# A change to a kernel

A Trainium2 kernel in Tile. Each change is traced through the code before it is run; then its result is given, and at the end why.

## The inputs

From the reference program:

~~~python
kernel_name = 'mk_gnn_ffn_d1_gnn_r32_d85fd0'
~~~

The reference program's inputs, by name, type and shape:

~~~text
x: float32 [625, 512]
src: int32 [10625]
dst: int32 [10625]
edge_type_8: int32 [10625]
L0_gnn_W_self: float32 [512, 512]
L0_gnn_b_self: float32 [512]
L0_gnn_W_rel: float32 [16, 512, 512]
L0_gnn_b_rel: float32 [16, 512]
L0_ffn_router_w: float32 [16, 512]
L0_ffn_gate_w: float32 [16, 512, 1024]
L0_ffn_up_w: float32 [16, 512, 1024]
L0_ffn_down_w: float32 [16, 1024, 512]
~~~

## The kernel

This version passes the check below. Parts that the changes do not touch are left out, as marked.

~~~python
from contextlib import ExitStack
from itertools import chain
import concourse.bass as bass
import concourse.tile as tile
from concourse import mybir
from concourse.bass import ds, ts
from concourse._compat import with_exitstack
F32 = mybir.dt.float32
BF16 = mybir.dt.bfloat16
F16 = mybir.dt.float16
I32 = mybir.dt.int32
U32 = mybir.dt.uint32
AF = mybir.ActivationFunctionType
ALU = mybir.AluOpType
AX = mybir.AxisListType
ET = mybir.EngineType
P = 128
N = 625
NT = 5
NP = NT * P
E = 10625
EC = 84
EP = EC * P
D = 512
KD = D // P
R = 8
NX = 16
F = 1024
KF = F // P
EPS = 1e-5
NCH = EC + NT - 1
HP = P // 2
SMALL, WIDE = 5, 9
ORDER = [14, 0, 5, 6, 1, 7, 8, 2, 9, 10, 3, 11, 12, 13, 4]
SCOL = WIDE + 1
NBS = SCOL + 1 + SMALL
NOV = (2 * N) // P + SMALL
NB = NBS + NOV
SG = 6
CG = 4
AWAY = 4096.0
@with_exitstack
def kernel_body(
    ctx: ExitStack,
    tc: tile.TileContext,
# ... lines 46 to 58 left out
):
    nc = tc.nc
    PSUM = bass.MemoryType.PSUM
    dram = ctx.enter_context(tc.tile_pool(name="dram", bufs=1, space=bass.MemoryType.DRAM))
    const = ctx.enter_context(tc.tile_pool(name="const", bufs=1))
    act = ctx.enter_context(tc.tile_pool(name="act", bufs=1))
    small = ctx.enter_context(tc.tile_pool(name="small", bufs=2))
    wts = ctx.enter_context(tc.tile_pool(name="wts", bufs=2))
    h_tab = [dram.tile([R * NP, D], F32, name=f"h_tab{d}") for d in range(2)]
    hn_rows = dram.tile([NP, D], F32, name="hn_rows")
    xs = act.tile([P, NT, D], F32, name="xs")
    for j in range(NT):
        nc.sync.dma_start(xs[:, j, :], x[ts(j, P), :])
    src_i = const.tile([P, EC], I32, name="src_i")
    dst_i = const.tile([P, EC], I32, name="dst_i")
    rel_i = const.tile([P, EC], I32, name="rel_i")
# ... lines 75 to 77 left out
    rw = const.tile([P, KD, NX], F32, name="rw")
    nc.scalar.dma_start(rw, router_w.rearrange("(k p) e -> p k e", p=P))
    diff = const.tile([P, P], I32, name="diff")
    nc.gpsimd.iota(diff, pattern=[[1, P]], base=0, channel_multiplier=-1)
    ident = const.tile([P, P], F32, name="ident")
    nc.vector.tensor_scalar(ident, diff, 0.0, None, op0=ALU.is_equal)
    before = const.tile([P, P], BF16, name="before")
    nc.vector.tensor_scalar(before, diff, 0.0, None, op0=ALU.is_gt)
    ones = const.tile([P, P], BF16, name="ones")
    nc.vector.memset(ones, 1.0)
    count_i = const.tile([P, P], I32, name="count_i")
    nc.gpsimd.iota(count_i, pattern=[[1, P]], base=0, channel_multiplier=0)
    count_f = const.tile([P, P], F32, name="count_f")
    nc.vector.tensor_copy(count_f, count_i)
    count_h = const.tile([P, P], F16, name="count_h")
    nc.vector.tensor_copy(count_h, count_i)
    zeros = const.tile([P, D], F32, name="zeros")
    nc.vector.memset(zeros, 0.0)
    def layernorm(o):
        mv = small.tile([P, NT, 2], F32, name="mv")
        for j in range(NT):
            st = small.tile([P, 6], F32, name="st")
            nc.vector.bn_stats(st, xs[:, j, :])
            nc.vector.bn_aggr(mv[:, j, :], st)
        var = small.tile([P, NT], F32, name="var")
        nc.vector.tensor_scalar(var, mv[:, :, 1], EPS, None, op0=ALU.add)
        root = small.tile([P, NT], F32, name="root")
        nc.scalar.activation(root, var, AF.Sqrt)
        r0 = small.tile([P, NT], F32, name="r0")
        nc.vector.reciprocal(r0, root)
        t0 = small.tile([P, NT], F32, name="t0")
# ... lines 109 to 111 left out
        r1 = small.tile([P, NT], F32, name="r1")
        nc.vector.tensor_tensor(r1, r0, t0, ALU.mult)
        for j in range(NT):
            nc.vector.tensor_scalar(
                o[:, j, :], xs[:, j, :], mv[:, j, 0:1], r1[:, j : j + 1],
                op0=ALU.subtract, op1=ALU.mult,
            )
    def load_expert(e):
        wg = wts.tile([P, KD, F], F32, name="wg")
        wu = wts.tile([P, KD, F], F32, name="wu")
        wd = wts.tile([P, KF, D], F32, name="wd")
        for t, w in ((wg, gate_w), (wu, up_w), (wd, down_w)):
            s = w[e] if isinstance(e, int) else w[ds(e, 1)].rearrange("o k f -> (o k) f")
            nc.sync.dma_start(t, s.rearrange("(k p) f -> p k f", p=P))
        return wg, wu, wd
    agg = act.tile([P, NT * D], F32, name="agg")
    with ExitStack() as gnn:
        gw = gnn.enter_context(tc.tile_pool(name="gw", bufs=2))
        gact = gnn.enter_context(tc.tile_pool(name="gact", bufs=1))
        gsort = gnn.enter_context(tc.tile_pool(name="gsort", bufs=2))
        goh = gnn.enter_context(tc.tile_pool(name="goh", bufs=3))
        gin = gnn.enter_context(tc.tile_pool(name="gin", bufs=9))
        pt = gnn.enter_context(tc.tile_pool(name="pt", bufs=2, space=PSUM))
        ph = gnn.enter_context(tc.tile_pool(name="ph", bufs=3, space=PSUM))
        pm = gnn.enter_context(tc.tile_pool(name="pm", bufs=2, space=PSUM))
        pslot = gnn.enter_context(tc.tile_pool(name="pslot", bufs=1, space=PSUM))
        def load_w(w, b):
            wt = gw.tile([P, KD, D], F32, name="wt")
            nc.sync.dma_start(wt, w.rearrange("(k p) o -> p k o", p=P))
            bt = gw.tile([P, D], F32, name="bt")
            nc.sync.dma_start(bt, b[None, :].to_broadcast([P, D]))
            return wt, bt
        ws, bs = load_w(w_self, b_self)
        xn = agg.rearrange("p (j d) -> p j d", j=NT)
        layernorm(xn)
        xT = gact.tile([P, KD, NP], F32, name="xT")
        for j in range(NT):
            pT = pt.tile([P, KD, P], F32, name="pT")
            for k in range(KD):
                nc.tensor.transpose(pT[:, k, :], xn[:, j, ts(k, P)], ident)
            nc.scalar.copy(xT[:, :, ts(j, P)], pT)
        def linear(wt, j):
            o = ph.tile([P, D], F32, name="o")
            for k in range(KD):
                nc.tensor.matmul(o, xT[:, k, ts(j, P)], wt[:, k, :], start=(k == 0), stop=(k == KD - 1))
            return o
        for j in range(NT):
            nc.vector.tensor_tensor(agg[:, ts(j, D)], linear(ws, j), bs, ALU.add)
        def relation(d, r):
            wt, bt = load_w(w_rel[d * R + r], b_rel[d * R + r])
            for j in range(NT):
                hs = goh.tile([P, D], F32, name="hs", bufs=3)
                nc.vector.tensor_tensor(hs, linear(wt, j), bt, ALU.add)
                nc.scalar.dma_start(h_tab[d][r * NP + j * P : r * NP + (j + 1) * P, :], hs)
        def sort(d, found):
            key, other = (src_i, dst_i) if d == 0 else (dst_i, src_i)
            row = gsort.tile([P, EC], I32, name="row")
            nc.vector.scalar_tensor_tensor(row, rel_i, float(NP), other, op0=ALU.mult, op1=ALU.add)
            def bits(i, what, by, name, dtype=F32):
                t = gsort.tile([P, EC], I32, name="bits")
                nc.vector.tensor_scalar(t, i, by, None, op0=what)
                o = gsort.tile([P, EC], dtype, name=name)
                nc.vector.tensor_copy(o, t)
                return o
            bucket = bits(key, ALU.logical_shift_right, 7, "bucket")
            local = bits(key, ALU.bitwise_and, P - 1, "local")
            low3 = bits(row, ALU.bitwise_and, 7, "low3")
            vals = gsort.tile([P, EC, 2], F16, name="vals")
            hi = gsort.tile([P, EC], I32, name="bits")
# ... lines 181 to 185 left out
            hot = gsort.tile([P, NT, EC], F32, name="hot", bufs=1)
            upto = gsort.tile([P, NT, EC], F32, name="upto", bufs=1)
# ... lines 188 to 192 left out
            total = gsort.tile([P, NT], BF16, name="total")
            nc.vector.tensor_copy(total, upto[:, :, EC - 1])
            pc = pt.tile([P, 16], F32, name="pc", tag="pT")
            nc.tensor.matmul(pc[:, :NT], ones, total, start=True, stop=True)
            nc.tensor.matmul(pc[:, 8 : 8 + NT], before, total, start=True, stop=True)
            nch_i = gsort.tile([P, NT], I32, name="nch_i")
            nc.vector.tensor_scalar(nch_i, pc[:, :NT], float(P - 1), None, op0=ALU.add)
            nc.vector.tensor_scalar(nch_i, nch_i, 7, None, op0=ALU.logical_shift_right)
            nch = gsort.tile([P, NT], F32, name="nch")
            nc.vector.tensor_copy(nch, nch_i)
            ends = gsort.tile([P, NT], F32, name="ends")
            nc.vector.tensor_tensor_scan(ends, nch, zeros[:, :NT], 0.0, op0=ALU.add, op1=ALU.add)
            off = gsort.tile([P, NT], F32, name="off")
# ... lines 206 to 213 left out
            slot = gsort.tile([P, EC], F32, name="slot")
            nc.vector.tensor_reduce(slot, upto.rearrange("p j c -> p c j"), AX.X, ALU.add)
            slot_i = gsort.tile([P, EC], I32, name="slot_i")
# ... lines 217 to 219 left out
            cols = gsort.tile([P, NCH], F32, name="cols")
# ... lines 221 to 225 left out
            cols_i = gsort.tile([P, NCH], I32, name="cols_i")
            nc.vector.tensor_scalar(cols_i, cols, float(D), None, op0=ALU.mult)
            yield
            ps = pslot.tile([P, 2, NCH], F32, name="ps")
            for g in range(EC // SG):
                cs = ts(g, SG)
                at = gsort.tile([P, SG, P], F16, name="at")
# ... lines 233 to 238 left out
                oc = gsort.tile([P, SG, NCH], F16, name="oc")
# ... lines 240 to 245 left out
                val = gsort.tile([P, SG, 2, NCH], F16, name="val")
# ... lines 247 to 256 left out
            got = gsort.tile([P, 2, NCH], F32, name="got")
            nc.scalar.copy(got, ps)
            low_i = gsort.tile([P, NCH], I32, name="low_i")
            nc.vector.tensor_copy(low_i, got[:, 1, :])
            part = gsort.tile([P, NCH], I32, name="part")
            nc.vector.tensor_scalar(part, low_i, 7, None, op0=ALU.logical_shift_right)
            rows = gsort.tile([P, NCH], I32, name="rows")
# ... lines 264 to 266 left out
            node = gsort.tile([P, NCH], F32, name="node")
# ... lines 268 to 270 left out
        def collect(d, rows, node, cols_i):
            for c in range(NCH):
                g = gin.tile([P, D], F32, name="g")
                nc.gpsimd.indirect_dma_start(
                    out=g, out_offset=None, in_=h_tab[d],
                    in_offset=bass.IndirectOffsetOnAxis(ap=rows[:, c : c + 1], axis=0),
                )
                if c % CG == 0:
                    to = goh.tile([P, CG, P], F32, name="to")
                    nc.vector.tensor_tensor(
                        to,
                        count_f[:, None, :].to_broadcast([P, CG, P]),
                        node[:, c : c + CG, None].to_broadcast([P, CG, P]),
                        ALU.is_equal,
                    )
                m = pm.tile([P, D], F32, name="m")
                nc.tensor.matmul(m, to[:, c % CG, :], g, start=True, stop=True)
                col = nc.values_load(
                    cols_i[0:1, c : c + 1], engines=[ET.DVE], min_val=0, max_val=(NT - 1) * D,
                    skip_runtime_bounds_check_because="a sum of four comparisons, times 512",
                )
                dest = agg[:, ds(col, D)]
                nc.vector.tensor_tensor(dest, dest, m, ALU.add)
        found = ([], [])
        pieces = chain(sort(0, found[0]), sort(1, found[1]))
        next(pieces)
        for r in range(R):
            relation(0, r)
            for _ in range(4):
                next(pieces, None)
        for _ in pieces:
            pass
        collect(0, *found[0])
        for r in range(R):
            relation(1, r)
        collect(1, *found[1])
    with ExitStack() as moe:
        work = moe.enter_context(tc.tile_pool(name="work", bufs=2))
        ract = moe.enter_context(tc.tile_pool(name="ract", bufs=1))
        pg = moe.enter_context(tc.tile_pool(name="pg", bufs=4, space=PSUM))
        pr = moe.enter_context(tc.tile_pool(name="pr", bufs=2, space=PSUM))
        py = moe.enter_context(tc.tile_pool(name="py", bufs=2, space=PSUM))
        for j in range(NT):
            nc.vector.scalar_tensor_tensor(
                xs[:, j, :], agg[:, ts(j, D)], 0.0, xs[:, j, :], op0=ALU.max, op1=ALU.add
            )
        hn = ract.tile([P, NT, D], F32, name="hn")
        layernorm(hn)
        for j in range(NT):
            nc.scalar.dma_start(hn_rows[ts(j, P), :], hn[:, j, :])
            nc.scalar.dma_start(out[ts(j, P), :], xs[:, j, :])
        valid = ract.tile([P, 1], F32, name="valid")
        nc.vector.tensor_scalar(valid, diff[:, 0:1], float(-(N - (NT - 1) * P)), None, op0=ALU.is_gt)
        inval = ract.tile([P, 1], F32, name="inval")
        nc.vector.tensor_scalar(inval, valid, -1.0, None, op0=ALU.add)
        half = ract.tile([P, 1], F32, name="half")
        nc.vector.tensor_scalar(half, diff[:, 0:1], float(-HP), None, op0=ALU.is_le)
        told = ract.tile([P, NT, 2, 5], BF16, name="told")
        token_i = ract.tile([P, NT], I32, name="token_i")
        for j in range(NT):
            nc.vector.tensor_scalar(
                token_i[:, j : j + 1], diff[:, 0:1], -1.0, float(j * P + 1), op0=ALU.mult, op1=ALU.add
            )
        nc.vector.tensor_scalar(
            token_i[:, NT - 1 :], token_i[:, NT - 1 :], valid, None, op0=ALU.mult
        )
        bits = ract.tile([P, NT], I32, name="bits")
# ... lines 338 to 341 left out
        tie = ract.tile([P, NX], F32, name="tie")
        nc.vector.tensor_scalar(tie, count_f[:, :NX], 0.0, 65536.0, op0=ALU.is_equal, op1=ALU.mult)
        nc.vector.tensor_tensor(tie, tie, count_f[:, :NX], ALU.add)
        lg = ract.tile([P, NT, NX], F32, name="lg")
        top = ract.tile([P, NT, 8], F32, name="top")
        idx = ract.tile([P, NT, 8], U32, name="idx")
        for j in range(NT):
            pT = pr.tile([P, KD, P], F32, name="pT")
            for k in range(KD):
                nc.tensor.transpose(pT[:, k, :], hn[:, j, ts(k, P)], ident)
            hT = work.tile([P, KD, P], F32, name="hT", bufs=1)
            nc.scalar.copy(hT, pT)
            pl = py.tile([P, NX], F32, name="pl", tag="y")
            for k in range(KD):
                nc.tensor.matmul(pl, hT[:, k, :], rw[:, k, :], start=(k == 0), stop=(k == KD - 1))
            nc.vector.tensor_copy(lg[:, j, :], pl)
            nc.vector.max(top[:, j, :], lg[:, j, :])
            nc.vector.max_index(idx[:, j, :], top[:, j, :], lg[:, j, :])
        idx_f = ract.tile([P, NT, 2], F32, name="idx_f")
        nc.vector.tensor_copy(idx_f, idx[:, :, :2])
        nc.vector.tensor_scalar(
            idx_f[:, NT - 1], idx_f[:, NT - 1], valid, inval, op0=ALU.mult, op1=ALU.add
        )
        hot2 = ract.tile([P, NT, 2, NX], F32, name="hot2")
        nc.vector.tensor_tensor(
            hot2.rearrange("p j i e -> p (j i) e"),
            count_f[:, None, :NX].to_broadcast([P, 2 * NT, NX]),
            idx_f.rearrange("p j i -> p (j i)")[:, :, None].to_broadcast([P, 2 * NT, NX]),
            ALU.is_equal,
        )
        mask = ract.tile([P, NT, NX], BF16, name="mask")
        nc.vector.tensor_tensor(mask, hot2[:, :, 0], hot2[:, :, 1], ALU.add)
        place = py.tile([P, NT + 1, NX], F32, name="place", tag="y")
        nc.tensor.matmul(place[:, 0, :], before, mask[:, 0, :], start=True, stop=True)
        for j in range(1, NT + 1):
            for i in range(j):
                nc.tensor.matmul(
                    place[:, j, :], ones, mask[:, i, :], start=(i == 0), stop=(j == NT and i == NT - 1)
                )
            if j < NT:
                nc.tensor.matmul(place[:, j, :], before, mask[:, j, :], start=False, stop=True)
        low = ract.tile([P, NT], F32, name="low")
        nc.vector.tensor_tensor(low, top[:, :, 1], top[:, :, 0], ALU.subtract)
        ex = ract.tile([P, NT], F32, name="ex")
        nc.scalar.activation(ex, low, AF.Exp)
        den = ract.tile([P, NT], F32, name="den")
        nc.vector.tensor_scalar(den, ex, 1.0, None, op0=ALU.add)
        wt2 = ract.tile([P, NT, 2], F32, name="wt2")
        nc.vector.reciprocal(wt2[:, :, 0], den)
        nc.vector.tensor_tensor(wt2[:, :, 1], ex, wt2[:, :, 0], ALU.mult)
        nc.vector.tensor_scalar(wt2[:, NT - 1], wt2[:, NT - 1], valid, None, op0=ALU.mult)
        nc.vector.tensor_copy(told[:, :, :, 2], wt2)
        nc.vector.tensor_tensor(wt2, wt2, told[:, :, :, 2], ALU.subtract)
        nc.vector.tensor_copy(told[:, :, :, 3], wt2)
        nc.vector.tensor_tensor(told[:, :, :, 4], wt2, told[:, :, :, 3], ALU.subtract)
        def read(who, nb):
            token = ract.tile([P, nb], F32, name=f"token{nb}")
            nc.vector.scalar_tensor_tensor(
                token, who[:, :, 0], 8.0, who[:, :, 1], op0=ALU.mult, op1=ALU.add
            )
            get = ract.tile([P, nb], I32, name=f"get{nb}")
            nc.vector.tensor_scalar(get, token, -1.0, 0.0, op0=ALU.add, op1=ALU.max)
            weight = ract.tile([P, nb], F32, name=f"weight{nb}")
            nc.vector.tensor_tensor(weight, who[:, :, 2], who[:, :, 3], ALU.add)
            nc.vector.tensor_tensor(weight, weight, who[:, :, 4], ALU.add)
            away = ract.tile([P, nb], F32, name=f"away{nb}")
            nc.vector.tensor_scalar(away, token, 0.0, AWAY, op0=ALU.is_equal, op1=ALU.mult)
            add = ract.tile([P, nb], I32, name=f"add{nb}")
            nc.vector.scalar_tensor_tensor(add, token, -1.0, away, op0=ALU.add, op1=ALU.add)
            return token, get, weight, away, add
        at0 = ract.tile([P, NT, P], BF16, name="at0")
        nc.vector.tensor_tensor(
            at0,
            count_f[:, None, :].to_broadcast([P, NT, P]),
            place[:, :NT, 0:1].to_broadcast([P, NT, P]),
            ALU.is_equal,
        )
        val0 = ract.tile([P, 2 * NT, 5], BF16, name="val0")
        nc.vector.tensor_tensor(
            val0,
            told.rearrange("p j i q -> p (j i) q"),
            hot2.rearrange("p j i e -> p (j i) e")[:, :, 0:1].to_broadcast([P, 2 * NT, 5]),
            ALU.mult,
        )
        pw0 = py.tile([P, 1, 5], F32, name="pw0", tag="y")
        for c in range(2 * NT):
            nc.tensor.matmul(
                pw0[:, 0, :], at0[:, c // 2, :], val0[:, c, :], start=(c == 0), stop=(c == 2 * NT - 1)
            )
        who0 = ract.tile([P, 1, 5], F32, name="who0")
        nc.vector.tensor_copy(who0, pw0)
        _, get0, weight0, _, add0 = read(who0, 1)
        def fetch(get, n=P):
            xb = work.tile([P, D], F32, name="xb", bufs=4)
            nc.gpsimd.indirect_dma_start(
                out=xb[:n], out_offset=None, in_=hn_rows,
                in_offset=bass.IndirectOffsetOnAxis(ap=get[:n], axis=0),
            )
            return xb
        xb0 = fetch(get0)
        def turned(xb, n):
            pT = pr.tile([P, KD, P], F32, name="pT")
            for k in range(KD):
                nc.tensor.transpose(pT[:, k, :n], xb[:n, ts(k, P)], ident[:n, :n])
            xbT = work.tile([P, KD, P], F32, name="xbT")
            nc.vector.tensor_copy(xbT[:, :, :n], pT[:, :, :n])
            return xbT
        def gated(hid, a, u):
            sil = work.tile([P, D], F32, name="sil")
            nc.scalar.activation(sil, a, AF.Silu)
            nc.vector.tensor_tensor(hid, sil, u, ALU.mult)
        def gate_up(wg, wu, xb):
            xbT = turned(xb, P)
            hid = work.tile([P, F], F32, name="hid")
            for f in range(F // D):
                a = pg.tile([P, D], F32, name="a", tag="gu")
                u = pg.tile([P, D], F32, name="u", tag="gu")
                for o, w in ((a, wg), (u, wu)):
                    for k in range(KD):
                        mm = nc.tensor.matmul(
                            o, xbT[:, k, :], w[:, k, ts(f, D)], start=(k == 0), stop=(k == KD - 1)
                        )
                gated(hid[:, ts(f, D)], a, u)
                if f == 0:
                    first_half = mm.ins
            return hid, first_half
        def down(wd, hid, weight, add):
            hidT = work.tile([P, KF, P], F32, name="hidT")
            for f in range(F // D):
                pT = pr.tile([P, KD, P], F32, name="pT")
                for k in range(KD):
                    nc.tensor.transpose(pT[:, k, :], hid[:, ts(f * KD + k, P)], ident)
                nc.scalar.copy(hidT[:, ts(f, KD), :], pT)
            y = py.tile([P, D], F32, name="y")
            for k in range(KF):
                nc.tensor.matmul(y, hidT[:, k, :], wd[:, k, :], start=(k == 0), stop=(k == KF - 1))
            ys = work.tile([P, D], F32, name="ys")
            nc.vector.tensor_scalar(ys, y, weight, None, op0=ALU.mult)
            nc.gpsimd.indirect_dma_start(
                out=out, in_=ys, in_offset=None,
                out_offset=bass.IndirectOffsetOnAxis(ap=add, axis=0),
                bounds_check=NP - 1, oob_is_err=False, compute_op=ALU.add,
            )
        def gate_up64(wg, wu, xb):
            xbT = turned(xb, HP)
            hid = work.tile([P, F], F32, name="hid")
            a = pg.tile([P, D], F32, name="a", tag="gu")
            u = pg.tile([P, D], F32, name="u", tag="gu")
            for o, w in ((a, wg), (u, wu)):
                for k in range(KD):
                    for f in range(F // D):
                        nc.tensor.matmul(
                            o[ts(f, HP), :], xbT[:, k, :HP], w[:, k, ts(f, D)],
                            start=(k == 0), stop=(k == KD - 1),
                        )
            gated(hid[:, :D], a, u)
            return hid, None
        def down64(wd, hid, weight, add):
            hidT = work.tile([P, KF, P], F32, name="hidT")
            pT = pr.tile([P, KD, P], F32, name="pT")
            for k in range(KD):
                nc.tensor.transpose(pT[:, k, :], hid[:, ts(k, P)], ident)
            nc.scalar.copy(hidT[:, :KD, :], pT)
            y = py.tile([P, D], F32, name="y")
            for k in range(KF):
                f, c = k // KD, k % KD
                for h in range(2):
                    nc.tensor.matmul(
                        y[ts(h, HP), : D // 2], hidT[:, c, ts(f, HP)], wd[:, k, ts(h, D // 2)],
                        start=(k == 0), stop=(k == KF - 1),
                    )
            ys = work.tile([P, D], F32, name="ys")
            nc.vector.tensor_scalar(ys[:, : D // 2], y[:, : D // 2], weight, None, op0=ALU.mult)
            nc.gpsimd.indirect_dma_start(
                out=out.rearrange("n (h d) -> (n h) d", h=2), in_=ys[:, : D // 2], in_offset=None,
                out_offset=bass.IndirectOffsetOnAxis(ap=add, axis=0),
                bounds_check=2 * NP - 1, oob_is_err=False, compute_op=ALU.add,
            )
        wg, wu, wd = load_expert(0)
        hid, midst = gate_up(wg, wu, xb0)
        waiting = (down, wd, hid, weight0, add0)
        def row(name):
            return ract.tile([P, NX], F32, name=name)
        key = row("key")
        nc.vector.scalar_tensor_tensor(key, place[:, NT, :], float(NX), tie, op0=ALU.mult, op1=ALU.add)
        less = ract.tile([P, NX, NX], F32, name="less")
        nc.vector.tensor_tensor(
            less,
            key[:, None, :].to_broadcast([P, NX, NX]),
            key[:, :, None].to_broadcast([P, NX, NX]),
            ALU.is_lt,
        )
        rank = row("rank")
        nc.vector.tensor_reduce(rank, less, AX.X, ALU.add)
        turn = ract.tile([1, NX, NX], F32, name="turn")
        nc.vector.tensor_tensor(
            turn,
            rank[0:1, None, :].to_broadcast([1, NX, NX]),
            count_f[0:1, :NX, None].to_broadcast([1, NX, NX]),
            ALU.is_equal,
        )
        nc.vector.tensor_tensor(
            turn, turn, count_f[0:1, None, :NX].to_broadcast([1, NX, NX]), ALU.mult
        )
        whose_f = ract.tile([1, NX], F32, name="whose_f")
        nc.vector.tensor_reduce(whose_f, turn, AX.X, ALU.add)
        whose = ract.tile([1, NX], I32, name="whose")
        nc.vector.tensor_copy(whose, whose_f)
        few, cap, t = row("few"), row("cap"), row("t")
        nc.vector.tensor_scalar(few, rank, float(SMALL), None, op0=ALU.is_lt)
        nc.vector.tensor_scalar(cap, few, float(-HP), float(P), op0=ALU.mult, op1=ALU.add)
        nc.vector.tensor_scalar(t, rank, float(SMALL + WIDE), float(HP), op0=ALU.is_equal, op1=ALU.mult)
        nc.vector.tensor_tensor(cap, cap, t, ALU.add)
        start = row("start")
        nc.vector.tensor_scalar(start, rank, float(P), float(-SMALL * P), op0=ALU.mult, op1=ALU.add)
        nc.vector.scalar_tensor_tensor(
            start, few, float((SCOL + 1 + SMALL) * P), start, op0=ALU.mult, op1=ALU.add
# ... lines 559 to 563 left out
        over_i = ract.tile([P, NX], I32, name="over_i")
# ... lines 565 to 574 left out
        n_more = ract.tile([1, 1], I32, name="n_more")
        nc.vector.tensor_copy(n_more, ends[0:1, NX - 1 : NX])
        later = ract.tile([1, NOV, NX], F32, name="later")
# ... lines 578 to 583 left out
        owner = ract.tile([1, NOV], F32, name="owner")
        nc.vector.tensor_reduce(owner, later, AX.X, ALU.add)
        owner_i = ract.tile([1, NOV], I32, name="owner_i")
        nc.vector.tensor_scalar(owner_i, owner, float(NX - 1), None, op0=ALU.min)
        def each(v):
            return v[:, None, :].to_broadcast([P, NT, NX])
        slot = ract.tile([P, NT, NX], F32, name="slot")
# ... lines 591 to 594 left out
        pick = ract.tile([P, NT, 2, NX], F32, name="pick")
        for i in range(2):
            nc.vector.tensor_tensor(pick[:, :, i], hot2[:, :, i], slot, ALU.mult)
        slot_f = ract.tile([P, 2 * NT], F32, name="slot_f")
        nc.vector.tensor_reduce(slot_f, pick.rearrange("p j i e -> p (j i) e"), AX.X, ALU.add)
        slot_i = ract.tile([P, 2 * NT], I32, name="slot_i")
        nc.vector.tensor_copy(slot_i, slot_f)
        part = ract.tile([P, 2 * NT], I32, name="part")
        sides = []
        for q, (what, by) in enumerate(((ALU.bitwise_and, P - 1), (ALU.logical_shift_right, 7))):
            nc.vector.tensor_scalar(part, slot_i, by, None, op0=what)
            sides.append(ract.tile([P, 2 * NT], F32, name=f"side{q}"))
            nc.vector.tensor_copy(sides[-1], part)
        at = ract.tile([P, 2 * NT, P], BF16, name="at")
# ... lines 609 to 614 left out
        block = ract.tile([P, 2 * NT, NB], BF16, name="block")
        nc.vector.tensor_tensor(
            block,
            count_f[:, None, :NB].to_broadcast([P, 2 * NT, NB]),
            sides[1][:, :, None].to_broadcast([P, 2 * NT, NB]),
            ALU.is_equal,
        )
        val = ract.tile([P, 2 * NT, NB, 5], BF16, name="val")
        nc.vector.tensor_tensor(
            val,
            block[:, :, :, None].to_broadcast([P, 2 * NT, NB, 5]),
            told.rearrange("p j i q -> p (j i) q")[:, :, None, :].to_broadcast([P, 2 * NT, NB, 5]),
            ALU.mult,
        )
        pw = py.tile([P, NB, 5], F32, name="pw", tag="y")
        with tc.issue_after(midst):
            for c in range(2 * NT):
                nc.tensor.matmul(pw, at[:, c, :], val[:, c], start=(c == 0), stop=(c == 2 * NT - 1))
        who = ract.tile([P, NB, 5], F32, name="who")
        nc.vector.tensor_copy(who, pw)
        nc.vector.tensor_copy(who[HP:, SCOL:NBS, :], who[:HP, SCOL:NBS, :])
        token, get_i, weight, away, add_i = read(who, NB)
        add2 = ract.tile([P, NBS - SCOL], F32, name="add2")
        nc.vector.tensor_tensor(add2, token[:, SCOL:NBS], away[:, SCOL:NBS], ALU.add)
        nc.vector.tensor_scalar(add2, add2, 2.0, -2.0, op0=ALU.mult, op1=ALU.add)
        add2_i = ract.tile([P, NBS - SCOL], I32, name="add2_i")
        nc.vector.tensor_scalar(add2_i, add2, half, None, op0=ALU.add)
        turns = []
        for r in ORDER:
            turns.append((r, r - SMALL if r >= SMALL else SCOL + 1 + r))
            if r == SMALL + WIDE:
                turns.append((r, SCOL))
        def rows_of(b):
            return fetch(get_i[:, b : b + 1], P if b < SCOL else HP)
        rows = [rows_of(b) for _, b in turns[:2]]
        held = None
        for i, (r, b) in enumerate(turns):
            if r != held:
                e = nc.values_load(
                    whose[0:1, r : r + 1], engines=[ET.SP], min_val=0, max_val=NX - 1,
                    skip_runtime_bounds_check_because="the place of a one among sixteen",
                )
                wg, wu, wd = load_expert(e)
                held = r
            if i + 2 < len(turns):
                rows.append(rows_of(turns[i + 2][1]))
            wide = b < SCOL
            hid, _ = (gate_up if wide else gate_up64)(wg, wu, rows[i])
            waiting[0](*waiting[1:])
            if wide:
                waiting = (down, wd, hid, weight[:, b : b + 1], add_i[:, b : b + 1])
            else:
                waiting = (down64, wd, hid, weight[:, b : b + 1], add2_i[:, b - SCOL : b - SCOL + 1])
        waiting[0](*waiting[1:])
        n_val = nc.values_load(
            n_more, min_val=0, max_val=NOV,
            skip_runtime_bounds_check_because="the blocks past each expert's slots, of 2 * 625 pairs",
        )
        with tc.For_i(0, n_val, 1) as b:
# ... lines 674 to 676 left out
            )
            wg, wu, wd = load_expert(e_val)
            get = work.tile([P, 1], I32, name="get")
            nc.vector.tensor_copy(get, get_i[:, ds(b + NBS, 1)])
            add = work.tile([P, 1], I32, name="add")
            nc.vector.tensor_copy(add, add_i[:, ds(b + NBS, 1)])
            wgt = work.tile([P, 1], F32, name="wgt")
            nc.vector.tensor_copy(wgt, weight[:, ds(b + NBS, 1)])
            down(wd, gate_up(wg, wu, fetch(get))[0], wgt, add)
def kernel(x, src, dst, edge_type_8, L0_gnn_W_self, L0_gnn_b_self, L0_gnn_W_rel, L0_gnn_b_rel,
           L0_ffn_router_w, L0_ffn_gate_w, L0_ffn_up_w, L0_ffn_down_w):
    import numpy as np
    import concourse.bacc as bacc
    from concourse.bass_utils import run_bass_kernel_spmd
    def edges(a, fill):
        a = np.asarray(a)
        return np.concatenate([a, np.full(EP - E, fill, a.dtype)]).reshape(P, EC)
    x = np.asarray(x)
    arrays = {
        "x": np.concatenate([x, np.zeros((NP - N, D), x.dtype)]),
        "src": edges(src, NP - 1),
        "dst": edges(dst, NP - 1),
        "rel": edges(edge_type_8, 0),
        "w_self": np.asarray(L0_gnn_W_self).T,
        "b_self": np.asarray(L0_gnn_b_self),
        "w_rel": np.asarray(L0_gnn_W_rel).transpose(0, 2, 1),
        "b_rel": np.asarray(L0_gnn_b_rel),
        "router_w": np.asarray(L0_ffn_router_w).T,
        "gate_w": np.asarray(L0_ffn_gate_w),
        "up_w": np.asarray(L0_ffn_up_w),
        "down_w": np.asarray(L0_ffn_down_w),
    }
    arrays = {f"in_{k}": np.ascontiguousarray(v) for k, v in arrays.items()}
    nc = bacc.Bacc("TRN2", target_bir_lowering=False, num_devices=1)
    args = [
        nc.dram_tensor(k, v.shape, mybir.dt.from_np(v.dtype), kind="ExternalInput").ap()
        for k, v in arrays.items()
    ]
    args.append(nc.dram_tensor("out_0", (NP, D), F32, kind="ExternalOutput").ap())
    with tile.TileContext(nc) as tc:
        kernel_body(tc, *args)
    r = run_bass_kernel_spmd(nc, [arrays], core_ids=[0])
    return np.asarray(r.results[0]["out_0"])[:N]
~~~

## The check

Each version is built for the chip and then run in the instruction-level simulator with its race detector on. The run must end, and the outputs must be finite and agree with the reference within bounds. A version can fail by a data race, a semaphore race, a deadlock, NaN or inf, wrong values, a read of memory that it has not written, or a refusal by the build. The simulator fills memory that was never written with NaN and refuses most reads of bytes that still belong to an earlier tile. Tile gives a tile its slot at its first write; tiles of one tag take their slots in the order in which the code first writes them, while other ready work may be reordered; a deadlock over slots is found when the kernel is built.

## Change 1, to the kernel above

~~~diff
--- before.py
+++ after.py
@@ -1,5 +1,5 @@
-from contextlib import ExitStack
-from itertools import chain
+from contextlib import ExitStack, nullcontext
+from itertools import chain, islice
 import concourse.bass as bass
 import concourse.tile as tile
 from concourse import mybir
@@ -116,13 +116,16 @@
                 o[:, j, :], xs[:, j, :], mv[:, j, 0:1], r1[:, j : j + 1],
                 op0=ALU.subtract, op1=ALU.mult,
             )
+    early = []
     def load_expert(e):
         wg = wts.tile([P, KD, F], F32, name="wg")
         wu = wts.tile([P, KD, F], F32, name="wu")
         wd = wts.tile([P, KF, D], F32, name="wd")
         for t, w in ((wg, gate_w), (wu, up_w), (wd, down_w)):
             s = w[e] if isinstance(e, int) else w[ds(e, 1)].rearrange("o k f -> (o k) f")
-            nc.sync.dma_start(t, s.rearrange("(k p) f -> p k f", p=P))
+            behind = tc.issue_after(early.pop(0)) if early else nullcontext()
+            with behind:
+                nc.sync.dma_start(t, s.rearrange("(k p) f -> p k f", p=P))
         return wg, wu, wd
     agg = act.tile([P, NT * D], F32, name="agg")
     with ExitStack() as gnn:
@@ -135,9 +138,11 @@
         ph = gnn.enter_context(tc.tile_pool(name="ph", bufs=3, space=PSUM))
         pm = gnn.enter_context(tc.tile_pool(name="pm", bufs=2, space=PSUM))
         pslot = gnn.enter_context(tc.tile_pool(name="pslot", bufs=1, space=PSUM))
+        loads = []
         def load_w(w, b):
             wt = gw.tile([P, KD, D], F32, name="wt")
-            nc.sync.dma_start(wt, w.rearrange("(k p) o -> p k o", p=P))
+            load = nc.sync.dma_start(wt, w.rearrange("(k p) o -> p k o", p=P))
+            loads.append(load.ins)
             bt = gw.tile([P, D], F32, name="bt")
             nc.sync.dma_start(bt, b[None, :].to_broadcast([P, D]))
             return wt, bt
@@ -163,6 +168,7 @@
                 hs = goh.tile([P, D], F32, name="hs", bufs=3)
                 nc.vector.tensor_tensor(hs, linear(wt, j), bt, ALU.add)
                 nc.scalar.dma_start(h_tab[d][r * NP + j * P : r * NP + (j + 1) * P, :], hs)
+                yield
         def sort(d, found):
             key, other = (src_i, dst_i) if d == 0 else (dst_i, src_i)
             row = gsort.tile([P, EC], I32, name="row")
@@ -291,19 +297,23 @@
                 )
                 dest = agg[:, ds(col, D)]
                 nc.vector.tensor_tensor(dest, dest, m, ALU.add)
+                yield
         found = ([], [])
         pieces = chain(sort(0, found[0]), sort(1, found[1]))
         next(pieces)
         for r in range(R):
-            relation(0, r)
-            for _ in range(4):
+            for _ in relation(0, r):
                 next(pieces, None)
         for _ in pieces:
             pass
-        collect(0, *found[0])
-        for r in range(R):
-            relation(1, r)
-        collect(1, *found[1])
+        early.extend(loads[2:5])
+        chunks = collect(0, *found[0])
+        tiles = chain.from_iterable(relation(1, r) for r in range(R))
+        for i, _ in enumerate(tiles):
+            for _ in islice(chunks, (i + 1) * NCH // (R * NT) - i * NCH // (R * NT)):
+                pass
+        for _ in collect(1, *found[1]):
+            pass
     with ExitStack() as moe:
         work = moe.enter_context(tc.tile_pool(name="work", bufs=2))
         ract = moe.enter_context(tc.tile_pool(name="ract", bufs=1))
@@ -321,8 +331,9 @@
             nc.scalar.dma_start(out[ts(j, P), :], xs[:, j, :])
         valid = ract.tile([P, 1], F32, name="valid")
         nc.vector.tensor_scalar(valid, diff[:, 0:1], float(-(N - (NT - 1) * P)), None, op0=ALU.is_gt)
-        inval = ract.tile([P, 1], F32, name="inval")
-        nc.vector.tensor_scalar(inval, valid, -1.0, None, op0=ALU.add)
+        count_v = ract.tile([P, NX], F32, name="count_v")
+        nc.vector.tensor_scalar(count_v, count_f[:, :NX], 1.0, valid, op0=ALU.add, op1=ALU.mult)
+        nc.vector.tensor_scalar(count_v, count_v, -1.0, None, op0=ALU.add)
         half = ract.tile([P, 1], F32, name="half")
         nc.vector.tensor_scalar(half, diff[:, 0:1], float(-HP), None, op0=ALU.is_le)
         told = ract.tile([P, NT, 2, 5], BF16, name="told")
@@ -357,20 +368,16 @@
             nc.vector.tensor_copy(lg[:, j, :], pl)
             nc.vector.max(top[:, j, :], lg[:, j, :])
             nc.vector.max_index(idx[:, j, :], top[:, j, :], lg[:, j, :])
-        idx_f = ract.tile([P, NT, 2], F32, name="idx_f")
-        nc.vector.tensor_copy(idx_f, idx[:, :, :2])
-        nc.vector.tensor_scalar(
-            idx_f[:, NT - 1], idx_f[:, NT - 1], valid, inval, op0=ALU.mult, op1=ALU.add
-        )
         hot2 = ract.tile([P, NT, 2, NX], F32, name="hot2")
-        nc.vector.tensor_tensor(
-            hot2.rearrange("p j i e -> p (j i) e"),
-            count_f[:, None, :NX].to_broadcast([P, 2 * NT, NX]),
-            idx_f.rearrange("p j i -> p (j i)")[:, :, None].to_broadcast([P, 2 * NT, NX]),
-            ALU.is_equal,
-        )
         mask = ract.tile([P, NT, NX], BF16, name="mask")
-        nc.vector.tensor_tensor(mask, hot2[:, :, 0], hot2[:, :, 1], ALU.add)
+        for j in range(NT):
+            nc.vector.tensor_tensor(
+                hot2[:, j],
+                (count_f if j < NT - 1 else count_v)[:, None, :NX].to_broadcast([P, 2, NX]),
+                idx[:, j, :2, None].to_broadcast([P, 2, NX]),
+                ALU.is_equal,
+            )
+            nc.vector.tensor_tensor(mask[:, j], hot2[:, j, 0], hot2[:, j, 1], ALU.add)
         place = py.tile([P, NT + 1, NX], F32, name="place", tag="y")
         nc.tensor.matmul(place[:, 0, :], before, mask[:, 0, :], start=True, stop=True)
         for j in range(1, NT + 1):
@@ -380,27 +387,15 @@
                 )
             if j < NT:
                 nc.tensor.matmul(place[:, j, :], before, mask[:, j, :], start=False, stop=True)
-        low = ract.tile([P, NT], F32, name="low")
-        nc.vector.tensor_tensor(low, top[:, :, 1], top[:, :, 0], ALU.subtract)
-        ex = ract.tile([P, NT], F32, name="ex")
-        nc.scalar.activation(ex, low, AF.Exp)
-        den = ract.tile([P, NT], F32, name="den")
-        nc.vector.tensor_scalar(den, ex, 1.0, None, op0=ALU.add)
-        wt2 = ract.tile([P, NT, 2], F32, name="wt2")
-        nc.vector.reciprocal(wt2[:, :, 0], den)
-        nc.vector.tensor_tensor(wt2[:, :, 1], ex, wt2[:, :, 0], ALU.mult)
-        nc.vector.tensor_scalar(wt2[:, NT - 1], wt2[:, NT - 1], valid, None, op0=ALU.mult)
-        nc.vector.tensor_copy(told[:, :, :, 2], wt2)
-        nc.vector.tensor_tensor(wt2, wt2, told[:, :, :, 2], ALU.subtract)
-        nc.vector.tensor_copy(told[:, :, :, 3], wt2)
-        nc.vector.tensor_tensor(told[:, :, :, 4], wt2, told[:, :, :, 3], ALU.subtract)
-        def read(who, nb):
+        def rows_to_get(who, nb):
             token = ract.tile([P, nb], F32, name=f"token{nb}")
             nc.vector.scalar_tensor_tensor(
                 token, who[:, :, 0], 8.0, who[:, :, 1], op0=ALU.mult, op1=ALU.add
             )
             get = ract.tile([P, nb], I32, name=f"get{nb}")
             nc.vector.tensor_scalar(get, token, -1.0, 0.0, op0=ALU.add, op1=ALU.max)
+            return token, get
+        def rows_to_add(token, who, nb):
             weight = ract.tile([P, nb], F32, name=f"weight{nb}")
             nc.vector.tensor_tensor(weight, who[:, :, 2], who[:, :, 3], ALU.add)
             nc.vector.tensor_tensor(weight, weight, who[:, :, 4], ALU.add)
@@ -408,7 +403,7 @@
             nc.vector.tensor_scalar(away, token, 0.0, AWAY, op0=ALU.is_equal, op1=ALU.mult)
             add = ract.tile([P, nb], I32, name=f"add{nb}")
             nc.vector.scalar_tensor_tensor(add, token, -1.0, away, op0=ALU.add, op1=ALU.add)
-            return token, get, weight, away, add
+            return weight, away, add
         at0 = ract.tile([P, NT, P], BF16, name="at0")
         nc.vector.tensor_tensor(
             at0,
@@ -416,21 +411,15 @@
             place[:, :NT, 0:1].to_broadcast([P, NT, P]),
             ALU.is_equal,
         )
-        val0 = ract.tile([P, 2 * NT, 5], BF16, name="val0")
-        nc.vector.tensor_tensor(
-            val0,
-            told.rearrange("p j i q -> p (j i) q"),
-            hot2.rearrange("p j i e -> p (j i) e")[:, :, 0:1].to_broadcast([P, 2 * NT, 5]),
-            ALU.mult,
-        )
-        pw0 = py.tile([P, 1, 5], F32, name="pw0", tag="y")
-        for c in range(2 * NT):
-            nc.tensor.matmul(
-                pw0[:, 0, :], at0[:, c // 2, :], val0[:, c, :], start=(c == 0), stop=(c == 2 * NT - 1)
-            )
-        who0 = ract.tile([P, 1, 5], F32, name="who0")
-        nc.vector.tensor_copy(who0, pw0)
-        _, get0, weight0, _, add0 = read(who0, 1)
+        tok0 = ract.tile([P, NT], F16, name="tok0")
+        nc.vector.tensor_tensor(tok0, token_i, mask[:, :, 0], ALU.mult)
+        pw0 = py.tile([P, 1], F32, name="pw0", tag="y")
+        for j in range(NT):
+            nc.tensor.matmul(pw0, at0[:, j, :], tok0[:, j : j + 1], start=(j == 0), stop=(j == NT - 1))
+        get0 = ract.tile([P, 1], I32, name="get0")
+        nc.vector.tensor_scalar(get0, pw0, -1.0, 0.0, op0=ALU.add, op1=ALU.max)
+        token0 = ract.tile([P, 1], F32, name="token0")
+        nc.vector.tensor_copy(token0, pw0)
         def fetch(get, n=P):
             xb = work.tile([P, D], F32, name="xb", bufs=4)
             nc.gpsimd.indirect_dma_start(
@@ -439,32 +428,33 @@
             )
             return xb
         xb0 = fetch(get0)
-        def turned(xb, n):
+        def turned(xb, n, copy=nc.vector.tensor_copy):
             pT = pr.tile([P, KD, P], F32, name="pT")
             for k in range(KD):
                 nc.tensor.transpose(pT[:, k, :n], xb[:n, ts(k, P)], ident[:n, :n])
             xbT = work.tile([P, KD, P], F32, name="xbT")
-            nc.vector.tensor_copy(xbT[:, :, :n], pT[:, :, :n])
+            copy(xbT[:, :, :n], pT[:, :, :n])
             return xbT
         def gated(hid, a, u):
             sil = work.tile([P, D], F32, name="sil")
             nc.scalar.activation(sil, a, AF.Silu)
             nc.vector.tensor_tensor(hid, sil, u, ALU.mult)
+        def gate_up_half(wg, wu, xbT, hid, f):
+            a = pg.tile([P, D], F32, name="a", tag="gu")
+            u = pg.tile([P, D], F32, name="u", tag="gu")
+            for o, w in ((a, wg), (u, wu)):
+                for k in range(KD):
+                    last = nc.tensor.matmul(
+                        o, xbT[:, k, :], w[:, k, ts(f, D)], start=(k == 0), stop=(k == KD - 1)
+                    )
+            gated(hid[:, ts(f, D)], a, u)
+            return last.ins
         def gate_up(wg, wu, xb):
             xbT = turned(xb, P)
             hid = work.tile([P, F], F32, name="hid")
             for f in range(F // D):
-                a = pg.tile([P, D], F32, name="a", tag="gu")
-                u = pg.tile([P, D], F32, name="u", tag="gu")
-                for o, w in ((a, wg), (u, wu)):
-                    for k in range(KD):
-                        mm = nc.tensor.matmul(
-                            o, xbT[:, k, :], w[:, k, ts(f, D)], start=(k == 0), stop=(k == KD - 1)
-                        )
-                gated(hid[:, ts(f, D)], a, u)
-                if f == 0:
-                    first_half = mm.ins
-            return hid, first_half
+                gate_up_half(wg, wu, xbT, hid, f)
+            return hid
         def down(wd, hid, weight, add):
             hidT = work.tile([P, KF, P], F32, name="hidT")
             for f in range(F // D):
@@ -495,7 +485,7 @@
                             start=(k == 0), stop=(k == KD - 1),
                         )
             gated(hid[:, :D], a, u)
-            return hid, None
+            return hid
         def down64(wd, hid, weight, add):
             hidT = work.tile([P, KF, P], F32, name="hidT")
             pT = pr.tile([P, KD, P], F32, name="pT")
@@ -518,8 +508,23 @@
                 bounds_check=2 * NP - 1, oob_is_err=False, compute_op=ALU.add,
             )
         wg, wu, wd = load_expert(0)
-        hid, midst = gate_up(wg, wu, xb0)
-        waiting = (down, wd, hid, weight0, add0)
+        xbT0 = turned(xb0, P, nc.scalar.copy)
+        hid0 = work.tile([P, F], F32, name="hid")
+        midst = gate_up_half(wg, wu, xbT0, hid0, 0)
+        low = ract.tile([P, NT], F32, name="low")
+        nc.vector.tensor_tensor(low, top[:, :, 1], top[:, :, 0], ALU.subtract)
+        ex = ract.tile([P, NT], F32, name="ex")
+        nc.scalar.activation(ex, low, AF.Exp)
+        den = ract.tile([P, NT], F32, name="den")
+        nc.vector.tensor_scalar(den, ex, 1.0, None, op0=ALU.add)
+        wt2 = ract.tile([P, NT, 2], F32, name="wt2")
+        nc.vector.reciprocal(wt2[:, :, 0], den)
+        nc.vector.tensor_tensor(wt2[:, :, 1], ex, wt2[:, :, 0], ALU.mult)
+        nc.vector.tensor_scalar(wt2[:, NT - 1], wt2[:, NT - 1], valid, None, op0=ALU.mult)
+        nc.vector.tensor_copy(told[:, :, :, 2], wt2)
+        nc.vector.tensor_tensor(wt2, wt2, told[:, :, :, 2], ALU.subtract)
+        nc.vector.tensor_copy(told[:, :, :, 3], wt2)
+        nc.vector.tensor_tensor(told[:, :, :, 4], wt2, told[:, :, :, 3], ALU.subtract)
         def row(name):
             return ract.tile([P, NX], F32, name=name)
         key = row("key")
@@ -533,20 +538,6 @@
         )
         rank = row("rank")
         nc.vector.tensor_reduce(rank, less, AX.X, ALU.add)
-        turn = ract.tile([1, NX, NX], F32, name="turn")
-        nc.vector.tensor_tensor(
-            turn,
-            rank[0:1, None, :].to_broadcast([1, NX, NX]),
-            count_f[0:1, :NX, None].to_broadcast([1, NX, NX]),
-            ALU.is_equal,
-        )
-        nc.vector.tensor_tensor(
-            turn, turn, count_f[0:1, None, :NX].to_broadcast([1, NX, NX]), ALU.mult
-        )
-        whose_f = ract.tile([1, NX], F32, name="whose_f")
-        nc.vector.tensor_reduce(whose_f, turn, AX.X, ALU.add)
-        whose = ract.tile([1, NX], I32, name="whose")
-        nc.vector.tensor_copy(whose, whose_f)
         few, cap, t = row("few"), row("cap"), row("t")
         nc.vector.tensor_scalar(few, rank, float(SMALL), None, op0=ALU.is_lt)
         nc.vector.tensor_scalar(cap, few, float(-HP), float(P), op0=ALU.mult, op1=ALU.add)
@@ -629,16 +620,49 @@
         pw = py.tile([P, NB, 5], F32, name="pw", tag="y")
         with tc.issue_after(midst):
             for c in range(2 * NT):
-                nc.tensor.matmul(pw, at[:, c, :], val[:, c], start=(c == 0), stop=(c == 2 * NT - 1))
+                mm = nc.tensor.matmul(
+                    pw, at[:, c, :], val[:, c], start=(c == 0), stop=(c == 2 * NT - 1)
+                )
+        with tc.issue_after(mm.ins):
+            gate_up_half(wg, wu, xbT0, hid0, 1)
         who = ract.tile([P, NB, 5], F32, name="who")
         nc.vector.tensor_copy(who, pw)
         nc.vector.tensor_copy(who[HP:, SCOL:NBS, :], who[:HP, SCOL:NBS, :])
-        token, get_i, weight, away, add_i = read(who, NB)
+        token, get_i = rows_to_get(who, NB)
+        weight, away, add_i = rows_to_add(token, who, NB)
+        val0 = ract.tile([P, 2 * NT, 3], BF16, name="val0")
+        nc.vector.tensor_tensor(
+            val0, told.rearrange("p j i q -> p (j i) q")[:, :, 2:],
+            hot2.rearrange("p j i e -> p (j i) e")[:, :, 0:1].to_broadcast([P, 2 * NT, 3]), ALU.mult,
+        )
+        pv0 = py.tile([P, 1, 5], F32, name="pv0", tag="y")
+        for c in range(2 * NT):
+            nc.tensor.matmul(
+                pv0[:, 0, 2:], at0[:, c // 2, :], val0[:, c, :], start=(c == 0), stop=(c == 2 * NT - 1)
+            )
+        who0 = ract.tile([P, 1, 5], F32, name="who0")
+        nc.vector.tensor_copy(who0, pv0)
+        weight0, _, add0 = rows_to_add(token0, who0, 1)
+        waiting = (down, wd, hid0, weight0, add0)
         add2 = ract.tile([P, NBS - SCOL], F32, name="add2")
         nc.vector.tensor_tensor(add2, token[:, SCOL:NBS], away[:, SCOL:NBS], ALU.add)
         nc.vector.tensor_scalar(add2, add2, 2.0, -2.0, op0=ALU.mult, op1=ALU.add)
         add2_i = ract.tile([P, NBS - SCOL], I32, name="add2_i")
         nc.vector.tensor_scalar(add2_i, add2, half, None, op0=ALU.add)
+        turn = ract.tile([1, NX, NX], F32, name="turn")
+        nc.vector.tensor_tensor(
+            turn,
+            rank[0:1, None, :].to_broadcast([1, NX, NX]),
+            count_f[0:1, :NX, None].to_broadcast([1, NX, NX]),
+            ALU.is_equal,
+        )
+        nc.vector.tensor_tensor(
+            turn, turn, count_f[0:1, None, :NX].to_broadcast([1, NX, NX]), ALU.mult
+        )
+        whose_f = ract.tile([1, NX], F32, name="whose_f")
+        nc.vector.tensor_reduce(whose_f, turn, AX.X, ALU.add)
+        whose = ract.tile([1, NX], I32, name="whose")
+        nc.vector.tensor_copy(whose, whose_f)
         turns = []
         for r in ORDER:
             turns.append((r, r - SMALL if r >= SMALL else SCOL + 1 + r))
@@ -659,7 +683,7 @@
             if i + 2 < len(turns):
                 rows.append(rows_of(turns[i + 2][1]))
             wide = b < SCOL
-            hid, _ = (gate_up if wide else gate_up64)(wg, wu, rows[i])
+            hid = (gate_up if wide else gate_up64)(wg, wu, rows[i])
             waiting[0](*waiting[1:])
             if wide:
                 waiting = (down, wd, hid, weight[:, b : b + 1], add_i[:, b : b + 1])
@@ -682,7 +706,7 @@
             nc.vector.tensor_copy(add, add_i[:, ds(b + NBS, 1)])
             wgt = work.tile([P, 1], F32, name="wgt")
             nc.vector.tensor_copy(wgt, weight[:, ds(b + NBS, 1)])
-            down(wd, gate_up(wg, wu, fetch(get))[0], wgt, add)
+            down(wd, gate_up(wg, wu, fetch(get)), wgt, add)
 def kernel(x, src, dst, edge_type_8, L0_gnn_W_self, L0_gnn_b_self, L0_gnn_W_rel, L0_gnn_b_rel,
            L0_ffn_router_w, L0_ffn_gate_w, L0_ffn_up_w, L0_ffn_down_w):
     import numpy as np
~~~

### Trace

1. The hunks, in order.
- Imports: `nullcontext`, `islice`.
- `load_expert`: each weight DMA may be queued behind an instruction popped from `early`; tags `wg`, `wu`, `wd` of `wts` (bufs=2).
- `load_w`: records each `wt` load in `loads`.
- `relation` and `collect` become generators; `collect(0)` is interleaved with `relation(1, r)`; tags `g`, `to`, `m`, `hs`, `o`, tensors `h_tab`, `agg`.
- `inval` gives way to `count_v` [128, 16].
- `idx_f` goes; `hot2` and `mask` are written per `j` from `idx` (U32).
- The `wt2`/`told[..., 2:5]` block moves later; `read` splits into `rows_to_get` and `rows_to_add`.
- `val0`/`pw0`/`who0` give way to `tok0` (F16), `pw0` [128, 1] (tag `y`), `get0`, `token0`.
- `turned` takes a `copy`; `gate_up_half` is split out; `gate_up` and `gate_up64` return `hid` alone.
- Expert 0: half 0 early, half 1 behind the `pw` matmuls.
- New `val0` [128, 10, 3], `pv0` [128, 1, 5] (tag `y`), `who0`.
- The `turn`/`whose` block moves later.

2. The `early` edges. `loads[0]` is `w_self`, `loads[1..8]` are relations 0 to 7 of direction 0. `early.extend(loads[2:5])` takes three loads, and `load_expert(0)` pops one for each of `wg`, `wu`, `wd`. All are on `nc.sync`, the engine the new DMAs use. Can an edge close a cycle? The edges point to earlier instructions, and `wts` is opened outside `gnn` with both slots free at expert 0's load. After the three pops `early` is empty, so later experts and the `For_i` body get `nullcontext()`. No cycle forms.

3. The sort interleave. `relation(0, r)` yields NT = 5 times, so `next(pieces, None)` runs 40 times instead of 32. `for _ in pieces: pass` drains whatever remains, so `found[0]` and `found[1]` are complete before `collect(0, *found[0])` is formed. Parts of `sort` are left out; its statements keep their order among themselves.

4. The collect interleave. NCH = 84 + 5 − 1 = 88 and R·NT = 40. Trip 0 takes 88//40 − 0 = 2 chunks; trip 1 takes 4 − 2 = 2; trip 4 takes 11 − 8 = 3; trip 39 takes 88 − 85 = 3. The sum telescopes to 40·88//40 = 88, and the `yield` stands after the add into `dest`, so all 88 chunks are emitted. `collect(0)` gathers from `h_tab[0]`, written wholly before; `relation(1, r)` writes `h_tab[1]`, read only by `collect(1)` afterwards. The tags are disjoint: `g` (9 slots), `to` (3), `m` (2) against `hs` (3), `o` (3), `wt`/`bt` (2). A `to` tile lives over four chunks, and each of its readers needs only `g` and `m`, so the slot waits all point backward in program order.

5. `count_v`. `valid` is `diff[:, 0:1] > −113`, with `diff[p, 0] = −p`, so it is 1 for p < 113. (e + 1)·valid − 1 is e for valid partitions and −1 for the rest. For j = 4 an index 0..15 never equals −1, so padded tokens get all-zero `hot2`, as `inval` arranged. `idx` is read as U32; the Trainium skill's "VectorE: DVE Perf Modes" says the engine computes in fp32 and converts integer operands, exact below 2^24. Both inputs start at partition 0. `max_index` writes `idx[:, j, :]` before the read, and j = 0..4 covers all of `hot2` and `mask`.

6. `tok0` and `pw0`. `token_i` is j·128 + p + 1, at most 625 after `valid`; fp16 holds integers exactly to 2048. `mask[:, :, 0]` is 0 or 1, since two different top indices cannot both be 0. The matmul pairs a BF16 stationary `at0[:, j, :]` with an F16 moving column; whether the build takes that mix, the Trainium skill does not say, and the point stays open. `pw0` is [128, 1], `start` at j = 0, and the five matmuls write its whole extent. `get0` and `token0` each read one PSUM input on VectorE, all of it written.

7. `told`. Columns 2 to 4 are now written after half 0, still before `val` and the new `val0` read them. `tok0` does not read `told`. Columns 0 and 1 come from lines 338 to 341, left out and unchanged. The moved `Exp` sits next to `Silu` on ScalarE, which costs a table switch only.

8. PSUM slots. `pg` has 4 slots; half 0 takes `a`, `u`, half 1 two more. Tag `y` has 2 slots, first written in the order `pl`×5, `place`, `pw0`, `pw`, `pv0`, `y`. `place` holds one slot until `key` and `slot` are read; `pw0` frees the other after `token0`. `pw` then takes a free one. The edges `pw` after `midst` and half 1 after `mm.ins` both point backward. Half 0 needs `xb0`, `wg`, `wu`, none of which needs `pw`. `hid0` takes one `hid` slot, the first turn's `hid` the other, and `down` releases `hid0` before the third. No deadlock appears.

9. `pv0`. The ten matmuls are `matmul(pv0[:, 0, 2:], at0[:, c // 2, :], val0[:, c, :], ...)`. For c = 0, 5 and 9 alike the output is fp32 columns 2, 3, 4, bytes 8 to 19 of each partition. Who writes columns 0 and 1, bytes 0 to 7? No memset and no other instruction names `pv0`. The Trainium skill's "PSUM — Partial Sum Buffer" states that `first_mm` clears bits and not data, and that bytes the matmul does not write keep their old content. The next line is `nc.vector.tensor_copy(who0, pv0)`, over the full [128, 1, 5] shape, bytes 0 to 19. Whichever slot of `y` `pv0` gets, it was used before, by `place` (bytes 0 to 383) or by the `pl`/`pw0`/`pw` sequence. `pl` alone covers bytes 0 to 63. Bytes 0 to 7 therefore still belong to an earlier tile when the copy reads them. `rows_to_add` uses only `who[:, :, 2:5]` and `token0`, so the values would not reach the output, but the read itself is of the kind the simulator refuses.

10. Remaining places. Names `weight1`, `away1`, `add1` and `weight{NB}` stay distinct. `whose` is written before its first `values_load`. `rank` is still live. The new SBUF tiles are tens of bytes per partition, so no space sum is needed.

11. Weighing. The build comes first, and the mixed BF16/F16 matmul of step 6 is a possible refusal that nothing printed settles. The stale read of step 9 is certain on every schedule once the build succeeds, and it comes before any `down` writes a result. No race or deadlock was found ahead of it. The forecast is a refused read of `pv0[:, 0, 0:2]` at `tensor_copy(who0, pv0)`.

Verdict before the run: it reads memory that it has not written, or goes out of bounds (chance of passing: 4 in 100).

### Result

The version read memory that it had not written, or went out of bounds.

~~~text
RuntimeError: Attempt to read data for psum tensor pv0_3686 (id: 289) accessed memory that's potentially conflicting with
  - place_3502 (line 381, id: 281)
~~~

## Trying a fix

Step 9 found this fault: the refused read is of `pv0`, at `tensor_copy(who0, pv0)`, and the conflicting earlier tile is `place`, one of the candidates named there. The repair tried here confines the copy to columns 2 to 4, the only ones written and later used.

~~~diff
--- before.py
+++ after.py
@@ -642,5 +642,5 @@
             )
         who0 = ract.tile([P, 1, 5], F32, name="who0")
-        nc.vector.tensor_copy(who0, pv0)
+        nc.vector.tensor_copy(who0[:, :, 2:], pv0[:, :, 2:])
         weight0, _, add0 = rows_to_add(token0, who0, 1)
         waiting = (down, wd, hid0, weight0, add0)
~~~

The ten matmuls write exactly the three columns that the copy now reads, and `rows_to_add` reads only columns 2, 3 and 4 of `who0`, so its unwritten columns stay unread. No tile or slot is added. The build had already succeeded, mixed matmul of `pw0` included. What remains is a value fault or race later in the run, behind the stopped read; the trace found none, so a pass is likely. Chance of passing: 92 in 100.

The patched version passed the check.

The pass confirms that the whole-tile copy of `pv0` was the refused read, and the check found no second fault behind it; the patched version was not run on a chip. The patch cures the fault: the copy now reads just the columns that the ten matmuls write. It gives up no overlap and no part of the change. The printed code shows no other place to mend.

## Why change 1 failed

The rule comes from the check's statement: most reads of bytes that still belong to an earlier tile are refused. The original kernel's full copy `tensor_copy(who0, pw0)` was safe because its matmuls wrote `pw0[:, 0, :]`, all five columns.

Only the checker objects (not run on a chip): by the Trainium skill's "PSUM — Partial Sum Buffer", the unwritten bytes stay readable with their old data, here copied into two columns of `who0` that nothing reads.

The trace in hindsight. Step 9 decided it, and it holds. The message settles which earlier tile held the slot, which step 9 left open.

The run reached the simulator, so the build accepts step 6's BF16 `at0` with F16 `tok0` matmul, and the patched version's pass shows that its values agree there; the chip's handling of that pair is not run. The trace named no second fault, and none appeared.

Step 8's claim that `place` is held for `slot` rested on left-out lines, as did step 7's writers of `told` columns 0 and 1. Step 3 marked the left-out parts of `sort`.

To carry over. When a change narrows what is written of a tile, compare the bytes that all writes of that tile cover with the extent of every later read of it. A read that reaches past them takes in bytes that the tile never wrote, and the simulator refuses most reads of those that still belong to an earlier tile of the slot.
